# A change to a kernel

A Trainium2 kernel in raw Bass. Each change is traced through the code before it is run; then its result is given, and at the end why.

## The inputs

From the reference program:

~~~python
kernel_name = 'mk_adaln_d2_jaxref_r8_42ce68'
~~~

The reference program's inputs, by name, type and shape:

~~~text
L0_attn_x: float32 [2, 1024, 128]
L0_attn_W_rvk: float32 [384, 128]
L0_attn_W_out: float32 [128, 128]
L0_attn_time_decay: float32 [128]
L0_attn_time_first: float32 [128]
L0_ffn_Wr: float32 [128, 8]
L0_ffn_br: float32 [8]
L0_ffn_W1: float32 [8, 128, 512]
L0_ffn_b1: float32 [8, 512]
L0_ffn_W2: float32 [8, 512, 128]
L0_ffn_b2: float32 [8, 128]
L0_c: float32 [2, 128]
L0_wmod: float32 [128, 768]
L1_attn_time_maa_x: float32 [1, 1, 128]
L1_attn_time_maa_w: float32 [1, 1, 128]
L1_attn_time_maa_k: float32 [1, 1, 128]
L1_attn_time_maa_v: float32 [1, 1, 128]
L1_attn_time_maa_r: float32 [1, 1, 128]
L1_attn_time_maa_g: float32 [1, 1, 128]
L1_attn_maa_w1: float32 [128, 160]
L1_attn_maa_w2: float32 [5, 32, 128]
L1_attn_time_decay: float32 [1, 1, 128]
L1_attn_td_w1: float32 [128, 64]
L1_attn_td_w2: float32 [64, 128]
L1_attn_u: float32 [16, 8]
L1_attn_Wr: float32 [128, 128]
L1_attn_Wk: float32 [128, 128]
L1_attn_Wv: float32 [128, 128]
L1_attn_Wg: float32 [128, 128]
L1_attn_Wo: float32 [128, 128]
L1_attn_ln_g: float32 [128]
L1_attn_ln_b: float32 [128]
L1_ffn_W1: float32 [8, 512, 128]
L1_ffn_W2: float32 [8, 128, 512]
L1_ffn_Wr: float32 [8, 128]
L1_c: float32 [2, 128]
L1_wmod: float32 [128, 768]
~~~

## The kernel

This version passes the check below. Parts that the changes do not touch are left out, as marked.

~~~python
from contextlib import ExitStack
import numpy as np
import concourse.bass as bass
# ... lines 4 to 9 stand in the diff
P = 128
NB = 2
T = 1024
N = NB * T
BLK = 512
NBLK = N // BLK
BPB = T // BLK
# ... lines 17 to 27 left out
HK = 8
EMIX = 32
EDEC = 64
LN_EPS = 1e-5
# ... lines 32 to 37 stand in the diff
C_COND = 12
NCOL = 16
MIXES = ("w", "k", "v", "r", "g")
KVR_PAIR = ((0, 1, 3), (2, 0, 1))
TABLE = ("gelu_and_others", "silu_and_others")
STEP_ACC = 6
T_OUT0, T_LN1, T_ROUTE1 = 15, 18, 34
T_LN2, T_PROJ, PROJ_STEP = 9, 24, 3
T_GN, T_LN3, T_ROUTE3 = 2, 18, 34
def run(parts):
    for _ in parts:
        pass
def between(parts):
    due = [next(parts)]
    def after(step):
        while due[0] is not None and due[0] <= step:
            due[0] = next(parts, None)
    return after
def weave(one, other, ratio):
    for _ in one:
        for _ in range(ratio):
            next(other, None)
    run(other)
def program(nc, x_d, wrvk_d, wout0_d, cols_d, wmod_d, wp_d, b1_d, b2_d, br_d, wr_d,
            maaw1_d, maaw2_d, tdw1_d, tdw2_d, wproj_d, const_d, out_d, gate_d):
    with ExitStack() as ctx:
        def sb(name, shape, dt=F32):
            return ctx.enter_context(nc.sbuf_tensor(name, shape, dt))
        def sem(name):
            return ctx.enter_context(nc.semaphore(name))
# ... lines 68 to 74 left out
        g_hi = sb("g_hi", [P, RING, BLK], F32R)
        g_lo = sb("g_lo", [P, RING, BLK], F32R)
        sel = sb("sel", [P, HK, P], F32R)
        cols = sb("cols", [P, NCOL])
# ... lines 79 to 85 stand in the diff
        cond = sb("cond", [P, 2 * NB])
        one_c = sb("one_c", [P, 2, 2, NB])
        gate = sb("gate", [P, 2, 2, NB])
# ... lines 89 to 100 left out
        wproj = sb("wproj", [P, 5, P])
        consts = sb("consts", [P, 19, P])
        ident = consts[:, 17, :]
# ... lines 104 to 111 stand in the diff
        arena = sb("arena", [P, 26 * T + 8])
        at = [0]
        def view(width):
            a = arena[:, at[0]:at[0] + width]
            at[0] += width
# ... lines 117 to 119 left out
        ln_end = at[0]
# ... lines 121 to 124 left out
        at[0] = ln_end
# ... lines 126 to 131 left out
        A1 = [{k: view(T) for k in ("K", "R", "V", "G", "dec")}]
# ... lines 133 to 135 left out
        at[0] = ln_end
# ... lines 137 to 145 left out
        at[0] = state_end - T
# ... lines 147 to 149 left out
        s_x = [sem(f"x_loaded{i}") for i in range(NBLK)]; s_cols = sem("cols_loaded"); s_den = sem("attn0_denominator"); s_rden = sem("attn0_denominator_inverse"); s_ln = sem("log_taken"); s_small = sem("small_loaded"); s_mod_in = sem("mod_loaded")
        s_a0w = sem("attn0_weights_loaded"); s_const = sem("consts_loaded"); s_a1w = sem("attn1_weights_loaded")
        s_set = sem("constants_set")
        s_modps = sem("mod_products"); s_silu = sem("cond_silu"); s_mod = sem("mod_ready"); s_chain = sem("dve_chain")
        s_mean = sem("ln_mean"); s_xc = sem("ln_centred"); s_sq = sem("ln_squared"); s_var = sem("ln_var")
        s_std = sem("ln_std"); s_dg = sem("ln_inverse_on_diagonal"); s_rs = sem("ln_inverse_spread"); s_ge = sem("gn_inverse_expanded"); s_gr = sem("gn_inverse_spread"); s_h = sem("ln_h"); s_hsp = sem("ln_h_split")
        s_xup = sem("x_updated")
        s_kvr = sem("attn0_products"); s_ev0 = sem("attn0_evacuated"); s_pp = sem("attn0_running_max")
        s_arg = sem("attn0_exp_args"); s_argp = sem("attn0_pool_args"); s_exp = sem("attn0_exps")
        s_e2v = sem("attn0_weighted_values"); s_wkv = sem("attn0_wkv"); s_out0 = sem("attn0_out")
        s_wraw = [sem("w_raw_loaded0"), sem("w_raw_loaded1")]
        s_wsp = sem("w_split"); s_b1 = sem("bias1_placed")
        s_logit = sem("logits"); s_lev = sem("logits_shifted"); s_lexp = sem("logits_exp"); s_gate = sem("gates_ready")
        s_gT = sem("gates_turned"); s_gTs = sem("gates_turned_copied"); s_gdram = sem("gates_in_dram")
        s_g8 = sem("gates_rows_loaded"); s_gbc = [sem("gates_broadcast0"), sem("gates_broadcast1")]
        s_p1 = sem("first_products"); s_act = sem("hidden_activated"); s_lo = sem("hidden_low_part")
        s_p2 = sem("second_products"); s_ev = sem("expert_block_read"); s_bias2 = sem("bias2_products")
        s_mx = sem("attn1_proj_products"); s_mxa = sem("attn1_act_read"); s_mxd = sem("attn1_dve_read")
        s_xmx = sem("attn1_mixed_input"); s_xf = sem("attn1_mix_ready")
        s_ruk = sem("attn1_ruk"); s_dec = sem("attn1_decay"); s_acc = sem("expert_sum"); s_vsp = sem("attn1_v_split"); s_q = sem("attn1_q"); s_y0 = sem("attn1_y0")
# ... lines 170 to 176 stand in the diff
            b, o = i // BPB, (i % BPB) * BLK
            return H[:, b, 1 + o:1 + o + BLK]
        def ln_bank(l, b, i):
            return PP[:, (4 if (l, b) == (0, 1) else 6) + i, :]
        def side(i):
            return PP[:, 6 + i, :]
# ... lines 183 to 185 left out
        JOBS = [("mixA", "act"), ("mixB", "act"), ("Mw", "dve"), ("Mk", "dve"), ("td1", "act"), ("Mv", "dve"),
                ("k", "act"), ("td2", "act"), ("Mr", "dve"), ("v", "act"), ("Mg", "dve"), ("r", "act"), ("g", "act")]
        NACT = sum(r == "act" for _, r in JOBS)
        NDVE = len(JOBS) - NACT
        def read_count(b, idx, i):
            who = JOBS[idx][1]
            before = sum(r == who for _, r in JOBS[:idx])
            jobs = NACT if who == "act" else NDVE
            return (s_mxa if who == "act" else s_mxd), BPB * (jobs * b + before) + i + 1
        def job(name):
            return [n for n, _ in JOBS].index(name)
        ACC_HALF = BPB * (1 + NE)
        @block.sync
        def _(sp):
            sp.dma_start(cols[:], cols_d).then_inc(s_cols, 16)
# ... lines 201 to 221 left out
            def load_g(h, e, p):
# ... lines 223 to 225 left out
                src = gate_d[h, bass.ds(e, 1), :] if not isinstance(e, int) else gate_d[h, e:e + 1, :]
                sp.dma_start(gbc[:, p, :], src.rearrange("o n -> (o n)").partition_broadcast(P)).then_inc(s_gbc[p], 16)
            for h in range(HALVES):
# ... lines 229 to 231 left out
                if h == NB:
                    sp.wait_ge(s_yps, NB * HK)
# ... lines 234 to 247 left out
            for i in range(NBLK):
                sp.wait_ge(s_xup, 3 * NBLK + i + 1)
                sp.dma_start(blk(out_d, i), blk(x, i)).then_inc(s_done, 16)
            sp.wait_ge(s_done, 16 * NBLK)
        @block.gpsimd
        def _(pool):
# ... lines 254 to 266 stand in the diff
                    pool.wait_ge(s_p2, STEPS * (m - 1))
                pool.tensor_tensor(w_hi[:, p, :], w_raw[:, p, :], zero[:, 0:1].broadcast_to([P, 2 * FH]), ALU.add).then_inc(s_wsp, 1)
                pool.wait_ge(s_wsp, 2 * m + 1)
# ... lines 270 to 277 left out
            def attn0_values(b):
# ... lines 279 to 281 left out
                pool.tensor_tensor(A["K"], A["dE2"], A["V"], ALU.mult).then_inc(s_e2v, 1)
                pool.wait_ge(s_exp, 4 * b + 4)
                pool.tensor_tensor(A["p"], A["d2"], A["V"], ALU.mult).then_inc(s_e2v, 1)
# ... lines 285 to 290 left out
            for h in range(HALVES):
# ... lines 292 to 297 left out
                if h == NB - 1:
                    for n in range(NB * HK):
# ... lines 300 to 304 left out
                        pool.tensor_tensor(prod[n % 2], A1[n // HK]["R"], S[n % 2][:, 0:T], ALU.mult).then_inc(s_prod, 1)
        @block.scalar
        def _(act):
            act.dma_start(H[:, :, 1:1 + 6 * P], wmod_d).then_inc(s_mod_in, 16)
# ... lines 309 to 329 stand in the diff
                        act.wait_ge(s_kvr, 3 * b + n + 1)
                        act.activation(A0[b][name], pair(KVR_PAIR[b][n]), func).then_inc(s_ev0, 1)
                act.preload_act_table_set("natural_log_exp_and_others")
                for b in range(NB):
                    A = A0[b]
                    for name, (count, value) in (("dE1", (s_arg, 3 * b + 1)), ("dE2", (s_argp, 2 * b + 1)),
                                                 ("d2", (s_arg, 3 * b + 3)), ("d1", (s_argp, 2 * b + 2))):
                        act.wait_ge(count, value)
                        act.activation(A[name], A[name], ACT.Exp).then_inc(s_exp, 1)
                d, first = A0[0]["dE1"], A0[0]["dE2"]
                act.wait_ge(s_den, 1)
                act.activation(first, d, ACT.Ln).then_inc(s_ln, 1)
# ... lines 342 to 348 stand in the diff
                act.preload_act_table_set(TABLE[h // NB])
            def experts(h, beside=None):
                F = h // NB
                def step(n, s, e):
# ... lines 353 to 357 left out
                    if F == 0:
                        p = (s // STEPS) % 2
                        if s % STEPS == 0:
                            act.activation(b1e[:, p, :], b1[:, bass.ds(e * NC, NC)], ACT.Copy).then_inc(s_b1, 1)
                        act.wait_ge(s_b1, NE * h + e + 1)
                        kw = dict(bias=b1e[:, p, s % NC:s % NC + 1])
                    func = ACT.Gelu if F == 0 else ACT.Silu
# ... lines 365 to 371 left out
                if h == NB:
                    act.wait_ge(s_yps, NB * HK)
                if beside:
                    for i in range(BODIES):
                        body(i)
# ... lines 377 to 391 stand in the diff
                        if name == "mixA":
                            act.activation(blk(mixA[b], i), src, ACT.Tanh).then_inc(s_mxa, 1)
                        elif name == "mixB":
                            act.activation(blk(mixB[b], i)[0:EMIX], src[0:EMIX], ACT.Tanh).then_inc(s_mxa, 1)
# ... lines 396 to 447 stand in the diff
        @block.tensor
        def _(pe):
            pe.wait_ge(s_silu, 1)
# ... lines 451 to 457 left out
            def layer_norm(l, b, t=0):
                k0 = NBLK * l + BPB * b
                yield t
                for i in range(BPB):
                    if l == 0:
                        pe.wait_ge(s_x[BPB * b + i], 16)
                        pe.wait_ge(s_set, 2)
# ... lines 465 to 471 stand in the diff
                        last = pe.matmul(ln_bank(l, b, i)[:, n:n + 1], blk(sq[b], i)[:, n * P:(n + 1) * P],
                                         jmean[:, 0:1], start=True, stop=True)
                    last.then_inc(s_var, 1)
                yield t + 8
                for i in range(BPB):
                    pe.wait_ge(s_dg, k0 + i + 1)
                    pe.matmul(ln_bank(l, b, i), ones[:], blk(sq[b], i), start=True, stop=True).then_inc(s_rs, 1)
# ... lines 479 to 490 left out
            def attn0_out(b, t=0):
# ... lines 492 to 497 left out
                for i in range(BPB):
                    pe.matmul(side(i), wout0[:], blk(A0[b]["p"], i), start=True, stop=True).then_inc(s_out0, 1)
            def route(h, t=0):
                F, b = h // NB, h % NB
                yield t
                pe.wait_ge(s_h, NBLK * (2 * F + 1) + BPB * (b + 1))
                pe.wait_ge(s_small, 16 * 4)
                for n in range(NT):
                    last = pe.matmul(PP[:, 6, n * NE:(n + 1) * NE], H[:, b, 1 + n * P:1 + (n + 1) * P], wr[:, F, :],
                                     start=True, stop=True)
                last.then_inc(s_logit, 1)
                yield t + 11
                pe.wait_ge(s_gate, h + 1)
                pe.wait_ge(s_const, 16)
                pe.transpose(PP[0:NT * NE, 7, 0:P], sm3[:, 5, :, :].rearrange("p t e -> p (t e)"), ident).then_inc(s_gT, 1)
            def stage1(h, i, s):
# ... lines 514 to 522 left out
                if c == 0:
                    pe.wait_ge(s_hsp, 2 * (NBLK * F + k + 1))
# ... lines 525 to 545 left out
            def experts(h, beside=None, joined=False):
                def body(i, last=False):
                    for s in range(BODY):
# ... lines 549 to 551 left out
                        if h < NB and isinstance(i, int) and i == 0 and s == STEP_ACC:
                            pe.wait_ge(s_g8, 16 * (h + 1))
                            for k in range(BPB):
                                pe.matmul(side(k), b2[:], blk(g8, k)[0:NE], start=True, stop=True).then_inc(s_bias2, 1)
# ... lines 556 to 564 left out
            def attn1_proj(b, t=0):
                for idx, (name, reader) in enumerate(JOBS):
                    yield t + PROJ_STEP * idx
                    for i in range(BPB):
                        if idx:
                            pe.wait_ge(*read_count(b, idx - 1, i))
                        rows = P
                        if name in ("mixA", "mixB"):
                            pe.wait_ge(s_xmx, BPB * b + i + 1)
                            lhs, rows = (maaw1[:, 0:P], P) if name == "mixA" else (maaw1[:, P:5 * EMIX], EMIX)
                            src = y0[b]
                        elif name[0] == "M":
                            f = MIXES.index(name[1])
                            if f < 4:
                                pe.wait_ge(*read_count(b, 0, i))
                                lhs, src = maaw2[f * EMIX:(f + 1) * EMIX, :], mixA[b][f * EMIX:(f + 1) * EMIX]
                            else:
                                pe.wait_ge(*read_count(b, 1, i))
                                lhs, src = maaw2g[:], mixB[b][0:EMIX]
                        elif name == "td1":
                            pe.wait_ge(s_xf, BPB * 5 * b + i + 1)
                            lhs, src, rows = tdw1[:], xf[b][0], EDEC
                        elif name == "td2":
                            pe.wait_ge(*read_count(b, job("td1"), i))
                            lhs, src = tdw2[:], td1[b][0:EDEC]
                        else:
                            f = MIXES.index(name)
                            pe.wait_ge(s_xf, BPB * (5 * b + f) + i + 1)
                            lhs, src = wproj[:, {"k": 0, "v": 1, "r": 2, "g": 3}[name], :], xf[b][f % 2]
                        pe.matmul(side(i)[0:rows], lhs, blk(src, i), start=True, stop=True).then_inc(s_mx, 1)
            def attn1_state(b):
                def bonus():
                    pe.wait_ge(s_ruk, b + 1)
                    pe.wait_ge(s_mxa, BPB * NACT * (b + 1))
                    for i in range(BPB):
                        last = pe.matmul(PP[:, 4 + i, :], headones, blk(yy[b], i), start=True, stop=True)
                    last.then_inc(s_q, 1)
                def spread(j):
                    n = b * HK + j
                    pe.wait_ge(s_vsp, 2 * (b + 1))
                    if n >= 2:
                        pe.wait_ge(s_kv, n - 1)
                    for i in range(BPB):
                        at0 = PP[:, 2 * (n % 2) + i, :]
                        pe.matmul(at0, sel[:, j, :], blk(h_lo, BPB * b + i), start=True, stop=False)
                        last = pe.matmul(at0, sel[:, j, :], blk(h_hi, BPB * b + i), start=False, stop=True)
                    last.then_inc(s_vb, 1)
                def gather(j):
                    n = b * HK + j
                    pe.wait_ge(s_prod, n + 1)
                    if j == 0:
                        pe.wait_ge(s_y0, b + 1)
                    for i in range(BPB):
                        last = pe.matmul(PP[:, 4 + i, :], consts[:, HK + j, :], blk(prod[n % 2], i),
                                         start=(j == 0), stop=(j == HK - 1), skip_group_check=True)
                    last.then_inc(s_yps, 1)
                if b:
                    pe.wait_ge(s_y, b)
                spread(0)
                bonus()
                spread(1)
                for j in range(HK):
                    yield
                    if j + 2 < HK:
                        spread(j + 2)
                    gather(j)
            def group_norm(b, t=0):
                heads = P // HK
                yield t
# ... lines 634 to 647 stand in the diff
                        last = pe.matmul(side(i)[:, n * P:(n + 1) * P], blk(yy[b], i)[:, n * P:(n + 1) * P], ident,
                                         start=True, stop=True)
                    last.then_inc(s_gr, 1)
                yield t + 12
                for i in range(BPB):
                    pe.wait_ge(s_yn, BPB * b + i + 1)
                    pe.matmul(side(i), wproj[:, 4, :], blk(y0[b], i), start=True, stop=True).then_inc(s_out1, 1)
            run(layer_norm(0, 0))
            run(layer_norm(0, 1))
            attn0()
            run(attn0_out(0))
            run(layer_norm(1, 0))
            run(route(0))
            for s in range(LOOK):
                stage1(0, 0, s)
            def rest0():
                yield from attn0_out(1, T_OUT0)
                yield from layer_norm(1, 1, T_LN1)
                yield from route(1, T_ROUTE1)
            experts(0, between(rest0()), joined=True)
# ... lines 668 to 684 stand in the diff
                yield from group_norm(1, T_GN)
                yield from layer_norm(3, 1, T_LN3)
                yield from route(3, T_ROUTE3)
# ... lines 688 to 690 left out
        def _(dve):
            chain = [0]
            def link(ins):
                chain[0] += 1
                ins.then_inc(s_chain, 1)
                dve.wait_ge(s_chain, chain[0])
            def col(c):
                return cols[:, c:c + 1]
            dve.wait_ge(s_modps, 1)
            link(dve.tensor_copy(mod[:].rearrange("p l j b -> p (l j b)"), PP[:, 0, 0:2 * 6 * NB]))
            for l in range(2):
                sc, ga = mod[:, l, 1:6:3, :], mod[:, l, 2:6:3, :]
                dve.tensor_scalar(one_c[:, l], sc, 1.0, None, ALU.add).then_inc(s_mod, 1)
                link(dve.tensor_scalar(gate_sgn[:, l], ga, 0.0, 2.0, ALU.is_ge, ALU.mult))
                link(dve.tensor_scalar(gate_sgn[:, l], gate_sgn[:, l], -1.0, None, ALU.add))
                link(dve.tensor_tensor(gate_abs[:, l], gate_sgn[:, l], ga, ALU.mult))
                dve.scalar_tensor_tensor(gate[:, l], gate_abs[:, l], GATE_FLOOR, gate_sgn[:, l], ALU.max, ALU.mult).then_inc(s_mod, 1)
            dve.wait_ge(s_silu, 2)
# ... lines 709 to 729 stand in the diff
                    k = BPB * b + i
                    dve.wait_ge(s_rs, k0 + i + 1)
                    link(dve.scalar_tensor_tensor(blk(xc[b], i), blk(xc[b], i), one_c[:, L, half, b:b + 1],
                                                  ln_bank(l, b, i), ALU.mult, ALU.mult))
                    dve.tensor_scalar(h_blk(k), blk(xc[b], i), mod[:, L, 3 * half, b:b + 1], None, ALU.add).then_inc(s_h, 1)
                    if half:
                        yield t + 11 + 2 * i
                        dve.wait_ge(s_h, k0 + i + 1)
                        dve.tensor_copy(blk(h_hi, k), h_blk(k)).then_inc(s_hsp, 1)
                        dve.wait_ge(s_hsp, 2 * (NBLK * L + k) + 1)
                        dve.tensor_tensor(blk(h_lo, k), h_blk(k), blk(h_hi, k).bitcast(F32), ALU.subtract).then_inc(s_hsp, 1)
            def attn0_exponents(b):
# ... lines 742 to 747 left out
                dve.tensor_tensor_scan(A["pp"][:, 1:T + 1], wdec[:, 0:1].broadcast_to([P, T]), A["K"], NEG_BIG,
                                       ALU.add, ALU.max).then_inc(s_pp, 1)
# ... lines 750 to 752 left out
                dve.scalar_tensor_tensor(A["p"], A["K"], col(C_U0), prev, ALU.add, ALU.max).then_inc(s_arg, 1)
                dve.wait_ge(s_arg, 3 * b + 2)
                dve.scalar_tensor_tensor(A["d2"], A["K"], col(C_U0), A["p"], ALU.add, ALU.subtract).then_inc(s_arg, 1)
            def attn0_denominator(b):
# ... lines 757 to 765 left out
                dve.tensor_tensor(A["dE1"], A["dE1"], A["d2"], ALU.add).then_inc(s_den, 1)
# ... lines 767 to 773 left out
            def attn0_quotient0():
# ... lines 775 to 779 left out
                dve.scalar_tensor_tensor(A["p"], A["d1"], -1.0, A["R"], ALU.mult, ALU.mult).then_inc(s_wkv, 1)
            def attn0_quotient1(t):
# ... lines 782 to 788 left out
                link(dve.tensor_tensor(A["d1"], A["d1"], A["dE1"], ALU.mult))
                yield t + 9
                dve.wait_ge(s_ev0, 6)
                dve.tensor_tensor(A["p"], A["d1"], A["R"], ALU.mult).then_inc(s_wkv, 1)
            def attn0_add(b, t=0):
                yield t
                for i in range(BPB):
                    k = BPB * b + i
                    dve.wait_ge(s_out0, k + 1)
                    dve.scalar_tensor_tensor(blk(x, k), side(i), gate[:, 0, 0, b:b + 1], blk(x, k),
                                             ALU.mult, ALU.add).then_inc(s_xup, 1)
            def over_experts(k):
                return small[:, k, :].unsqueeze(2).broadcast_to([P, NT, NE])
# ... lines 802 to 808 stand in the diff
                else:
                    link(dve.tensor_copy(sm3[:, 0], logits))
                link(dve.tensor_reduce(small[:, 0, :], sm3[:, 0], AX_X, ALU.max))
# ... lines 812 to 814 left out
                link(dve.tensor_reduce(small[:, 1, :], sm3[:, 1], AX_X, ALU.add))
                link(dve.reciprocal(small[:, 2, :], small[:, 1, :]))
                link(dve.tensor_tensor(sm3[:, 0], sm3[:, 1], over_experts(2), ALU.mult))
                def pick(k, onehot):
                    link(dve.tensor_reduce(small[:, k, :], sm3[:, 0], AX_X, ALU.max))
                    link(dve.tensor_tensor(sm3[:, 2], sm3[:, 0], over_experts(k), ALU.is_equal))
                    link(dve.tensor_tensor(sm3[:, 2], sm3[:, 2], ranks, ALU.mult))
# ... lines 822 to 838 left out
                dve.tensor_tensor(gout, sm3[:, 3], sm3[:, 4], ALU.add).then_inc(s_gate, 1)
# ... lines 840 to 850 left out
            def read_block(h, i, r):
# ... lines 852 to 856 left out
                dve.tensor_tensor(etmp[:, r % 2, :], PP[:, 4 + r % 2, :], blk(gbc[:, p, :], r % BPB), ALU.mult).then_inc(s_ev, 1)
            def add_block(h, i, r):
                q = BPB * 2 * i + r
                at = blk(acc, BPB * (h % NB) + r % BPB)
                dve.wait_ge(s_ev, BPB * NE * h + q + 1)
                dve.wait_ge(s_acc, ACC_HALF * h + q + 1)
                dve.tensor_tensor(at, at, etmp[:, r % 2, :], ALU.add).then_inc(s_acc, 1)
            def start_sum(h):
                for k in range(BPB):
                    at = blk(acc, BPB * (h % NB) + k)
                    if h < NB:
                        dve.wait_ge(s_bias2, BPB * h + k + 1)
                        dve.tensor_copy(at, side(k)).then_inc(s_acc, 1)
                    else:
                        dve.memset(at, 0.0).then_inc(s_acc, 1)
            def finish(h):
# ... lines 873 to 876 left out
                for k in range(BPB * b, BPB * (b + 1)):
                    dve.wait_ge(s_acc, ACC_HALF * (h + 1) - BPB + k % BPB + 1)
                    dve.scalar_tensor_tensor(blk(x, k), blk(acc, k), gate[:, F, 1, b:b + 1], blk(x, k),
                                             ALU.mult, ALU.add).then_inc(s_xup, 1)
# ... lines 881 to 903 left out
            def attn1_proj(b, t=0):
                yield t
                for i in range(BPB):
                    h = h_blk(BPB * b + i)
                    hprev = H[:, b, i * BLK:(i + 1) * BLK]
                    dve.wait_ge(s_h, 2 * NBLK + BPB * (b + 1))
                    link(dve.tensor_tensor(blk(xx[b], i), hprev, h, ALU.subtract))
                    dve.scalar_tensor_tensor(blk(y0[b], i), blk(xx[b], i), col(C_MAA), h, ALU.mult, ALU.add).then_inc(s_xmx, 1)
# ... lines 912 to 918 stand in the diff
                        at = blk(xf[b][f % 2], i)
                        if f >= 2:
                            dve.wait_ge(s_mx, BPB * (len(JOBS) * b + users[f - 2]) + i + 1)
                        dve.wait_ge(s_mx, BPB * (len(JOBS) * b + idx) + i + 1)
                        dve.scalar_tensor_tensor(at, side(i), col(C_MAA + 1 + f), blk(xx[b], i), ALU.add,
                                                 ALU.mult).then_inc(s_mxd, 1)
                        dve.wait_ge(*read_count(b, idx, i))
                        dve.tensor_tensor(at, at, h_blk(BPB * b + i), ALU.add).then_inc(s_xf, 1)
                    f += 1
            def attn1_state(b):
                A = A1[b]
                def outer(j):
# ... lines 931 to 934 left out
                    dve.tensor_tensor(kv[b][n % 3], A["K"], pair(n % 2), ALU.mult).then_inc(s_kv, 1)
                def state(j):
# ... lines 937 to 940 left out
                    dve.tensor_tensor_scan(S[n % 2][:, 1:T + 1], A["dec"], kv[b][n % 3], 0.0, ALU.mult,
                                           ALU.add).then_inc(s_S, 1)
                hi, lo = h_hi[:, b * T:(b + 1) * T], h_lo[:, b * T:(b + 1) * T]
                dve.wait_ge(s_mxa, BPB * NACT * (b + 1))
                dve.wait_ge(s_mx, BPB * len(JOBS) * (b + 1))
                dve.wait_ge(s_dec, BPB * (b + 1))
# ... lines 947 to 949 left out
                dve.tensor_copy(hi, A["V"]).then_inc(s_vsp, 1)
                dve.wait_ge(s_vsp, 2 * b + 1)
# ... lines 952 to 958 stand in the diff
                dve.tensor_tensor(y0[b], A["V"], pair(2), ALU.mult).then_inc(s_y0, 1)
                for j in range(HK):
                    yield
                    if j + 1 < HK:
# ... lines 963 to 965 left out
                dve.wait_ge(s_yps, HK * (b + 1))
                dve.wait_ge(s_y0, b + 1)
# ... lines 968 to 991 stand in the diff
                    dve.scalar_tensor_tensor(blk(x, k), side(i), gate[:, 1, 0, b:b + 1], blk(x, k),
                                             ALU.mult, ALU.add).then_inc(s_xup, 1)
            run(layer_norm(0, 0))
            run(layer_norm(0, 1))
            attn0_exponents(0)
            attn0_exponents(1)
            run(attn0_denominator(0))
            run(attn0_numerator(0))
            attn0_quotient0()
            run(attn0_denominator(1))
            run(attn0_add(0))
            run(layer_norm(1, 0))
            run(route(0))
            def rest0():
                yield from attn0_numerator(1, 0)
                yield from attn0_quotient1(3)
                yield from attn0_add(1, T_OUT0 + 1)
                yield from layer_norm(1, 1, T_LN1)
                yield from route(1, T_ROUTE1)
            experts(0, between(rest0()))
            def start1():
                yield from layer_norm(2, 0, T_LN2)
# ... lines 1014 to 1026 stand in the diff
                yield from route(3, T_ROUTE3)
            dve.wait_ge(s_yps, NB * HK)
            experts(2, between(rest1()))
            experts(3, before=finish(2))
            run(finish(3))
def kernel(**inputs):
    import concourse.bacc as _bacc
    from concourse import mybir as _mybir
    from concourse.bass_utils import run_bass_kernel_spmd as _run
# ... lines 1036 to 1039 left out
    cols = np.zeros((P, NCOL), f32)
# ... lines 1041 to 1093 left out
~~~

## The check

Each version is built for the chip and then run in the instruction-level simulator with its race detector on. The run must end, and the outputs must be finite and agree with the reference within bounds. A version can fail by a data race, a semaphore race, a deadlock, NaN or inf, wrong values, a read of memory that it has not written, or a refusal by the build. The simulator fills memory that was never written with NaN and refuses most reads of bytes that still belong to an earlier tile.

## Change 1, to the kernel above

~~~diff
--- before.py
+++ after.py
@@ -4,6 +4,7 @@
 from concourse import mybir
 F32 = mybir.dt.float32
 F32R = mybir.dt.float32r
+I32 = mybir.dt.int32
 ALU = mybir.AluOpType
 ACT = mybir.ActivationFunctionType
 AX_X = mybir.AxisListType.X
@@ -32,6 +33,7 @@
 GN_EPS = 1e-5 * 8 ** 2
 NEG_BIG = -1e38
 GATE_FLOOR = 0.25
+ROOT_START = float(0x5F3759DF)
 C_TD0, C_U0 = 0, 1
 C_MAA = 2
 C_TD1, C_U1, C_LNG, C_LNB = 8, 9, 10, 11
@@ -79,7 +81,6 @@
         wrvk = sb("wrvk", [P, 3 * P])
         wout0 = sb("wout0", [P, P])
         jmean = sb("jmean", [P, P])
-        eps = sb("eps", [P, 2])
         mod = sb("mod", [P, 2, 6, NB])
         gate_abs = sb("gate_abs", [P, 2, 2, NB])
         gate_sgn = sb("gate_sgn", [P, 2, 2, NB])
@@ -104,8 +105,8 @@
         headones = consts[:, 16, :]
         ranks = consts[:, 18, 0:NT * NE].rearrange("p (t e) -> p t e", e=NE)
         ones = sb("ones", [P, P])
-        ln_rs = sb("ln_rs", [P, NBLK, BLK // P])
-        gn_rs = sb("gn_rs", [P, NB, BPB, BLK // P, P // HK])
+        ln_rs = sb("ln_rs", [P, 3, BPB, BLK // P])
+        gn_rs = sb("gn_rs", [P, 3, BPB, BLK // P, P // HK])
         headmean = sb("headmean", [P, P])
         small = sb("small", [P, 12, NT])
         sm3 = sb("sm3", [P, 6, NT, NE])
@@ -170,7 +171,7 @@
         s_vb = sem("attn1_v_spread"); s_kv = sem("attn1_kv"); s_S = sem("attn1_state"); s_prod = sem("attn1_r_state")
         s_yps = sem("attn1_y_added"); s_y = sem("attn1_y"); s_gm = sem("gn_mean"); s_gc = sem("gn_centred")
         s_gs = sem("gn_squared"); s_gv = sem("gn_var"); s_gd = sem("gn_std"); s_yn = sem("attn1_gated")
-        s_out1 = sem("attn1_out"); s_done = sem("out_stored")
+        s_wexp = sem("attn1_decay_rate"); s_G = sem("attn1_output_gate"); s_out1 = sem("attn1_out"); s_done = sem("out_stored")
         def blk(ap, i):
             return ap[:, i * BLK:(i + 1) * BLK]
         def h_blk(i):
@@ -254,13 +255,11 @@
             pool.memset(jmean[:], 1.0 / P).then_inc(s_set, 1)
             pool.memset(ones[:], 1.0).then_inc(s_set, 1)
             pool.memset(zero[:], 0.0).then_inc(s_set, 1)
-            pool.memset(eps[:, 0:1], LN_EPS).then_inc(s_set, 1)
-            pool.memset(eps[:, 1:2], GN_EPS).then_inc(s_set, 1)
             pool.memset(H[:, :, 0:1], 0.0).then_inc(s_set, 1)
             pool.wait_ge(s_const, 16)
             pool.tensor_copy(sel[:], consts[:, 0:HK, :]).then_inc(s_set, 1)
             pool.tensor_scalar(headmean[:], headones, 1.0 / HK, None, ALU.mult).then_inc(s_set, 1)
-            pool.wait_ge(s_set, 8)
+            pool.wait_ge(s_set, 6)
             def split_w(m, p, k):
                 pool.wait_ge(s_wraw[p], 16 * (k + 1))
                 if not (isinstance(m, int) and m < 2):
@@ -309,21 +308,12 @@
             act.wait_ge(s_cols, 16)
             act.activation(cond[:], cols[:, C_COND:C_COND + 2 * NB], ACT.Silu).then_inc(s_silu, 1)
             act.activation(wdec[:], cols[:, C_TD0:C_TD0 + 1], ACT.Exp).then_inc(s_silu, 1)
-            def layer_norm(l, b, t=0, table=None):
+            def layer_norm(l, b, t=0):
                 k0 = NBLK * l + BPB * b
-                yield t + 2
-                act.wait_ge(s_set, 4)
+                yield t + 3
                 for i in range(BPB):
                     act.wait_ge(s_xc, k0 + i + 1)
                     act.activation(blk(sq[b], i), blk(xc[b], i), ACT.Square).then_inc(s_sq, 1)
-                yield t + 4
-                act.preload_act_table_set("sqrt_and_others")
-                for i in range(BPB):
-                    act.wait_ge(s_var, k0 + i + 1)
-                    act.activation(ln_rs[:, BPB * b + i, :], ln_bank(l, b, i)[:, 0:BLK // P], ACT.Sqrt,
-                                   bias=eps[:, 0:1]).then_inc(s_std, 1)
-                if table:
-                    act.preload_act_table_set(table)
             def attn0():
                 for b in range(NB):
                     for n, (name, func) in enumerate((("K", ACT.Copy), ("V", ACT.Copy), ("R", ACT.Sigmoid))):
@@ -342,7 +332,7 @@
                 act.wait_ge(s_ln, 1)
                 act.activation(first, first, ACT.Exp, scale=-1.0).then_inc(s_rden, 1)
             def route(h, t=0):
-                yield t + 2
+                yield t + 3
                 act.preload_act_table_set("exp_and_others")
                 act.wait_ge(s_lev, h + 1)
                 act.activation(sm3[:, 1, :, :], sm3[:, 0, :, :], ACT.Exp).then_inc(s_lexp, 1)
@@ -377,15 +367,11 @@
                 else:
                     with act.Fori(0, BODIES) as i:
                         body(i)
-            def attn1_proj(b, t=0, table=None):
+            def attn1_proj(b, t=0):
                 for idx, (name, reader) in enumerate(JOBS):
-                    yield t + PROJ_STEP * idx + 1
+                    yield t + PROJ_STEP * idx + 2
                     if reader != "act":
                         continue
-                    if name == "td2":
-                        act.preload_act_table_set("exp_and_others")
-                    if name == "g":
-                        act.preload_act_table_set("silu_and_others")
                     for i in range(BPB):
                         src = side(i)
                         act.wait_ge(s_mx, BPB * (len(JOBS) * b + idx) + i + 1)
@@ -396,52 +382,56 @@
                         elif name == "td1":
                             act.activation(blk(td1[b], i)[0:EDEC], src[0:EDEC], ACT.Tanh).then_inc(s_mxa, 1)
                         elif name == "td2":
-                            act.activation(blk(A1[b]["dec"], i), src, ACT.Exp,
-                                           bias=cols[:, C_TD1:C_TD1 + 1]).then_inc(s_mxa, 1)
-                            act.wait_ge(*read_count(b, idx, i))
-                            act.activation(blk(A1[b]["dec"], i), blk(A1[b]["dec"], i), ACT.Exp,
-                                           scale=-1.0).then_inc(s_dec, 1)
+                            act.activation(blk(A1[b]["dec"], i), src, ACT.Copy).then_inc(s_mxa, 1)
                         elif name == "g":
-                            act.activation(blk(A1[b]["G"], i), src, ACT.Silu).then_inc(s_mxa, 1)
+                            act.activation(blk(A1[b]["G"], i), src, ACT.Copy).then_inc(s_mxa, 1)
                         else:
                             act.activation(blk(A1[b][name.upper()], i), src, ACT.Copy).then_inc(s_mxa, 1)
-                    if table and name in ("td2", "g"):
-                        act.preload_act_table_set(table)
-            def group_norm(b, t=0, table=None):
-                yield t + 2
+            def decay(b):
+                act.preload_act_table_set("exp_and_others")
+                for i in range(BPB):
+                    at = blk(A1[b]["dec"], i)
+                    act.wait_ge(*read_count(b, job("td2"), i))
+                    act.activation(at, at, ACT.Exp, bias=cols[:, C_TD1:C_TD1 + 1]).then_inc(s_wexp, 1)
+                for i in range(BPB):
+                    at = blk(A1[b]["dec"], i)
+                    act.wait_ge(s_wexp, BPB * b + i + 1)
+                    act.activation(at, at, ACT.Exp, scale=-1.0).then_inc(s_dec, 1)
+            def gates1(b):
+                act.preload_act_table_set(TABLE[1])
+                for i in range(BPB):
+                    act.wait_ge(*read_count(b, job("g"), i))
+                    act.activation(blk(A1[b]["G"], i), blk(A1[b]["G"], i), ACT.Silu).then_inc(s_G, 1)
+            def group_norm(b, t=0):
+                yield t + 3
                 for i in range(BPB):
                     act.wait_ge(s_gc, BPB * b + i + 1)
                     act.activation(blk(yy[b], i), blk(y0[b], i), ACT.Square).then_inc(s_gs, 1)
-                yield t + 4
-                act.preload_act_table_set("sqrt_and_others")
-                act.wait_ge(s_set, 5)
-                for i in range(BPB):
-                    act.wait_ge(s_gv, BPB * b + i + 1)
-                    act.activation(gn_rs[:, b, i].rearrange("p t h -> p (t h)"), side(i)[:, 0:BLK // HK],
-                                   ACT.Sqrt, bias=eps[:, 1:2]).then_inc(s_gd, 1)
-                if table:
-                    act.preload_act_table_set(table)
             for b in range(NB):
                 run(layer_norm(0, b))
             attn0()
             run(layer_norm(1, 0))
             run(route(0))
             def rest0():
-                yield from layer_norm(1, 1, T_LN1, TABLE[0])
+                yield from layer_norm(1, 1, T_LN1)
                 yield from route(1, T_ROUTE1)
             experts(0, between(rest0()))
             def start1():
-                yield from layer_norm(2, 0, T_LN2, TABLE[0])
-                yield from attn1_proj(0, T_PROJ, TABLE[0])
+                yield from layer_norm(2, 0, T_LN2)
+                yield from attn1_proj(0, T_PROJ)
             experts(1, between(start1()))
+            decay(0)
             run(layer_norm(2, 1))
             run(attn1_proj(1))
+            decay(1)
+            gates1(0)
+            gates1(1)
             run(group_norm(0))
             run(layer_norm(3, 0))
             run(route(2))
             def rest1():
-                yield from group_norm(1, T_GN, TABLE[1])
-                yield from layer_norm(3, 1, T_LN3, TABLE[1])
+                yield from group_norm(1, T_GN)
+                yield from layer_norm(3, 1, T_LN3)
                 yield from route(3, T_ROUTE3)
             experts(2, between(rest1()))
             experts(3)
@@ -465,7 +455,7 @@
                     else:
                         pe.wait_ge(s_xup, k0 - NBLK + i + 1)
                     pe.matmul(ln_bank(l, b, i), jmean[:], blk(x, BPB * b + i), start=True, stop=True).then_inc(s_mean, 1)
-                yield t + 3
+                yield t + 4
                 for i in range(BPB):
                     pe.wait_ge(s_sq, k0 + i + 1)
                     for n in range(BLK // P):
@@ -634,14 +624,14 @@
                 for i in range(BPB):
                     pe.wait_ge(s_y, b + 1)
                     pe.matmul(side(i), headmean[:], blk(yy[b], i), start=True, stop=True).then_inc(s_gm, 1)
-                yield t + 3
+                yield t + 4
                 for i in range(BPB):
                     pe.wait_ge(s_gs, BPB * b + i + 1)
                     for n in range(BLK // P):
                         last = pe.matmul(side(i)[:, n * heads:(n + 1) * heads], blk(yy[b], i)[:, n * P:(n + 1) * P],
                                          headmean[:, 0:P:HK], start=True, stop=True)
                     last.then_inc(s_gv, 1)
-                yield t + 7
+                yield t + 8
                 for i in range(BPB):
                     pe.wait_ge(s_ge, BPB * b + i + 1)
                     for n in range(BLK // P):
@@ -668,17 +658,19 @@
             def start1():
                 yield T_LN2
                 pe.wait_ge(s_a1w, 16 * 6)
-                pe.wait_ge(s_set, 8)
+                pe.wait_ge(s_set, 6)
                 yield from layer_norm(2, 0, T_LN2)
                 yield from attn1_proj(0, T_PROJ)
             experts(1, between(start1()))
-            run(layer_norm(2, 1))
-            run(attn1_proj(1))
-            run(attn1_state(0))
-            run(attn1_state(1))
-            run(group_norm(0))
-            run(layer_norm(3, 0))
-            run(route(2))
+            def join1():
+                yield from layer_norm(2, 1)
+                yield from attn1_proj(1)
+            weave(attn1_state(0), join1(), 2)
+            def normed0():
+                yield from group_norm(0)
+                yield from layer_norm(3, 0)
+                yield from route(2)
+            weave(attn1_state(1), normed0(), 1)
             for s in range(LOOK):
                 stage1(NB, 0, s)
             def rest1():
@@ -709,21 +701,29 @@
             link(dve.tensor_scalar(wdec[:], wdec[:], -1.0, None, ALU.mult))
             dve.wait_ge(s_mod, 4)
             dve.wait_ge(s_const, 16)
+            def inverse_root(at):
+                v, y, w = at
+                link(dve.tensor_scalar(y.bitcast(I32), v.bitcast(I32), -0.5, ROOT_START, ALU.mult, ALU.add))
+                for _ in range(3):
+                    link(dve.scalar_tensor_tensor(w, y, -0.5, v, ALU.mult, ALU.mult))
+                    link(dve.tensor_tensor(w, w, y, ALU.mult))
+                    link(dve.scalar_tensor_tensor(y, w, 1.5, y, ALU.add, ALU.mult))
             def layer_norm(l, b, t=0):
                 half, L = l % 2, l // 2
                 k0 = NBLK * l + BPB * b
-                yield t + 1
+                yield t + 2
                 for i in range(BPB):
                     dve.wait_ge(s_mean, k0 + i + 1)
                     dve.tensor_tensor(blk(xc[b], i), blk(x, BPB * b + i), ln_bank(l, b, i), ALU.subtract).then_inc(s_xc, 1)
                 yield t + 6
                 for i in range(BPB):
-                    k = BPB * b + i
-                    dve.wait_ge(s_std, k0 + i + 1)
-                    link(dve.reciprocal(ln_rs[:, k, :], ln_rs[:, k, :]))
+                    dve.wait_ge(s_var, k0 + i + 1)
+                    link(dve.tensor_scalar(ln_rs[:, 0, i, :], ln_bank(l, b, i)[:, 0:BLK // P], LN_EPS, None, ALU.add))
+                inverse_root([ln_rs[:, n].rearrange("p k t -> p (k t)") for n in range(3)])
+                for i in range(BPB):
                     dve.tensor_tensor(blk(sq[b], i).rearrange("p (t n) -> p t n", n=P),
                                       ident.unsqueeze(1).broadcast_to([P, BLK // P, P]),
-                                      ln_rs[:, k, :].unsqueeze(2).broadcast_to([P, BLK // P, P]),
+                                      ln_rs[:, 1, i, :].unsqueeze(2).broadcast_to([P, BLK // P, P]),
                                       ALU.mult).then_inc(s_dg, 1)
                 for i in range(BPB):
                     yield t + 10 + 2 * i
@@ -802,7 +802,7 @@
             def route(h, t=0):
                 F = h // NB
                 logits = PP[:, 6, 0:NT * NE].rearrange("p (t e) -> p t e", e=NE)
-                yield t + 1
+                yield t + 2
                 dve.wait_ge(s_logit, h + 1)
                 if F == 0:
                     link(dve.tensor_tensor(sm3[:, 0], logits, br[:].unsqueeze(1).broadcast_to([P, NT, NE]), ALU.add))
@@ -912,7 +912,7 @@
                 users = [job(n) for n in ("td1", "k", "v", "r", "g")]
                 f = 0
                 for idx, (name, reader) in enumerate(JOBS):
-                    yield t + PROJ_STEP * idx + 1
+                    yield t + PROJ_STEP * idx + 2
                     if reader != "dve":
                         continue
                     for i in range(BPB):
@@ -952,7 +952,6 @@
                 dve.tensor_tensor(lo, A["V"], hi.bitcast(F32), ALU.subtract).then_inc(s_vsp, 1)
                 if b:
                     dve.wait_ge(s_S, HK * b)
-                    dve.wait_ge(s_gr, BPB * (b - 1)) if b > 1 else None
                 dve.scalar_tensor_tensor(yy[b], A["R"], col(C_U1), A["K"], ALU.mult, ALU.mult).then_inc(s_ruk, 1)
                 outer(0)
                 dve.wait_ge(s_q, b + 1)
@@ -968,24 +967,28 @@
                 dve.tensor_tensor(yy[b], y0[b], pair(2), ALU.add).then_inc(s_y, 1)
             def group_norm(b, t=0):
                 k0 = BPB * b
-                yield t + 1
+                yield t + 2
                 for i in range(BPB):
                     dve.wait_ge(s_gm, k0 + i + 1)
                     dve.wait_ge(s_y, b + 1)
                     dve.tensor_tensor(blk(y0[b], i), blk(yy[b], i), side(i), ALU.subtract).then_inc(s_gc, 1)
-                for i in range(BPB):
-                    yield t + 5 + i
-                    dve.wait_ge(s_gd, k0 + i + 1)
-                    link(dve.reciprocal(gn_rs[:, b, i], gn_rs[:, b, i]))
+                yield t + 6
+                for i in range(BPB):
+                    dve.wait_ge(s_gv, k0 + i + 1)
+                    link(dve.tensor_scalar(gn_rs[:, 0, i].rearrange("p t h -> p (t h)"), side(i)[:, 0:BLK // HK],
+                                           GN_EPS, None, ALU.add))
+                inverse_root([gn_rs[:, n].rearrange("p k t h -> p (k t h)") for n in range(3)])
+                for i in range(BPB):
                     dve.tensor_copy(blk(yy[b], i).rearrange("p (t h k) -> p t h k", h=P // HK, k=HK),
-                                    gn_rs[:, b, i].unsqueeze(3).broadcast_to([P, BLK // P, P // HK, HK])).then_inc(s_ge, 1)
-                for i in range(BPB):
-                    yield t + 9 + i
+                                    gn_rs[:, 1, i].unsqueeze(3).broadcast_to([P, BLK // P, P // HK, HK])).then_inc(s_ge, 1)
+                for i in range(BPB):
+                    yield t + 10 + i
                     dve.wait_ge(s_gr, k0 + i + 1)
+                    dve.wait_ge(s_G, k0 + i + 1)
                     link(dve.scalar_tensor_tensor(blk(y0[b], i), blk(y0[b], i), col(C_LNG), side(i), ALU.mult, ALU.mult))
                     dve.scalar_tensor_tensor(blk(y0[b], i), blk(y0[b], i), col(C_LNB), blk(A1[b]["G"], i), ALU.add,
                                              ALU.mult).then_inc(s_yn, 1)
-                yield t + 13
+                yield t + 14
                 for i in range(BPB):
                     k = BPB * b + i
                     dve.wait_ge(s_out1, k + 1)
@@ -1014,13 +1017,15 @@
                 yield from attn1_proj(0, T_PROJ)
             experts(1, between(start1()), before=finish(0))
             run(finish(1))
-            run(layer_norm(2, 1))
-            run(attn1_proj(1))
-            run(attn1_state(0))
-            run(attn1_state(1))
-            run(group_norm(0))
-            run(layer_norm(3, 0))
-            run(route(2))
+            def join1():
+                yield from layer_norm(2, 1)
+                yield from attn1_proj(1)
+            weave(attn1_state(0), join1(), 2)
+            def normed0():
+                yield from group_norm(0)
+                yield from layer_norm(3, 0)
+                yield from route(2)
+            weave(attn1_state(1), normed0(), 2)
             def rest1():
                 yield from group_norm(1, T_GN)
                 yield from layer_norm(3, 1, T_LN3)
~~~

### Trace

1. Hunks in diff order.
 - `I32` and `ROOT_START` are added.
 - The `eps` tile is dropped.
 - `ln_rs` becomes [P,3,2,4] and `gn_rs` becomes [P,3,2,4,16].
 - Semaphores `s_wexp` and `s_G` are new.
 - Pool: two memsets are gone, and the wait on `s_set` goes 8 to 6.
 - ACT: the Sqrt steps are gone, td2 and g only copy, and `decay` and `gates1` are new.
 - PE: yields shift by one, the `s_set` wait becomes 6, and two `weave` calls replace seven `run` calls.
 - DVE: `inverse_root` is new, layer and group norm use it, yields shift, a dead `s_gr` wait is dropped, an `s_G` wait is added, and two `weave` calls appear.

2. `s_set` count. The increments left are jmean, ones, zero, H, sel and headmean, which makes 6. PE and Pool wait for 6. ACT's waits for 4 and 5 went with `eps`. DVE has no printed wait on it. PE's wait for 2 in layer norm is met by jmean and ones. The totals agree.

3. `inverse_root`. `y = -0.5*bits(v) + 0x5F3759DF` is computed in fp32 and written as int32. The Trainium skill says integer operands are converted and are exact only below 2^24, so the low bits round, which is harmless for a seed. Each round gives w = -0.5·y·v, then w·y, then (w+1.5)·y, which is Newton's step. Three rounds suffice. Every instruction goes through `link`, which waits for its completion, so y and w are never read stale. Slot 0 is filled for both i before the root, and slot 1 is read after it. Each fill reads one PSUM input, which is legal. The one shared copy of `ln_rs` is safe because PE waits for its reader's `s_dg` and DVE then waits for PE's `s_rs` before the next writer. The group norm width is 2·4·16 = 128, and `side(i)[:, 0:64]` matches BLK//HK = 64.

4. `decay(b)`. The first exp waits for the td2 copy through `read_count`. The second waits for `s_wexp` 2b+i+1, and `s_dec` reaches 2(b+1), which is what DVE asks. For g, the copy is followed by the wait on `read_count(b, job("g"), i)`, Silu and then `s_G`. DVE waits `s_G >= k0+i+1` before reading G. These are ordered.

5. PSUM banks under the weave. State uses banks 0-3 for spread and 4-5 for bonus and gather. `ln_bank(2,1)` and `side` use 6-7. There is no overlap. Arena aliases are decided in left-out lines.

6. Does the first weave keep PE and DVE in compatible order? `weave` advances `one` to a yield, then calls `next(other)` twice. PE's `attn1_state(0)` has exactly 8 yields, all printed, so 16 calls on `join1` precede the tail of state, which is `gather(7)`.
 PE calls:
 - #1 reaches `yield t`.
 - #2 does the means, #3 var, and #4 the `s_dg` spread, ending at the projection's first yield.
 - #5 does job 0 (mixA), so #n does job n-5.
 - #16 does job 11, "r".
 Only then comes `gather(7)`, the eighth increment of `s_yps`. Job 12 follows.

7. PE job 11 begins `pe.wait_ge(*read_count(b, idx - 1, i))` with b=1 and idx-1=10. Job 10 is "Mg", read by DVE. NDVE is 5 and four DVE jobs stand before it, so the wait is `s_mxd >= 2*(5+4)+0+1 = 19`. `gather(7)` therefore sits behind DVE's reading of Mg for b=1.

8. DVE calls on `join1`. Layer norm with l=2 has half=0, so its yields are t+2, t+6, t+10 and t+12. The projection has one yield t and then 13.
 - #1 is empty, #2 is xc, and #3 is the root and diagonal.
 - #4 and #5 are the two h blocks.
 - #6 is xx and y0.
 - #7 is job 0, so #n is job n-7.
 - #16 is job 9 and #17 is job 10, Mg.
 With one yield per j in `attn1_state`, 16 calls run before its tail. The tail holds `dve.wait_ge(s_yps, HK * (b + 1))`, which is 8. So DVE waits for `s_yps` 8 before Mg, while PE waits for Mg before making `s_yps` 8. No other engine increments either, so the cycle closes.

9. Could an early start save it? DVE's queue is strict FIFO, and PE starts its matmuls in program order with the wait at the head. `s_mxd` stands at 18 after Mr of b=1 (10 from b=0, 8 from b=1), one short of 19. The cycle holds.

10. DVE's loop has three left-out lines after `if j + 1 < HK:`. Could a yield hide there? Suppose one does. Then about 30 calls fit, and the first weave drains `join1` before the tail. The second weave must then be tested with the same generator. PE's `normed0` gets 8 calls: #1 is empty, #2 gm, #3 gv, #4 gr, #5 out1, #6 mean, #7 var and #8 rs. The logits of `route(2)` thus come after `gather(7)` of b=1, which waits for `s_prod` 16.

11. DVE's `normed0` yields 5 times in group norm (t+2, t+6, t+10, t+11, t+14) and 6 times in layer norm 3, then once at route's t+2. Call #13 waits for `s_logit` 3. With extra yields it would fall near j=3, long before the states that the last products need. PE's logits stand behind `gather(7)`, so that reading also stops. A hidden yield only moves the hang to the second weave.

12. Is an earlier stop possible? Inside the experts calls, PE var is at t+4 after DVE xc at t+2 and ACT at t+3. DVE reads var at t+6, PE spreads at t+8, and DVE reads at t+10. Projection readers at +2 precede the next PE step at +3. T_LN2+12 = 21 is below T_PROJ 24. Nothing there blocks.

13. Weighing. The arithmetic, semaphores and banks of the new root, decay and gates hold on the printed lines. The weave ratios do not fit the two engines' yield counts. PE sits before job 11 of batch 1 at `s_mxd >= 19` and DVE sits at `s_yps >= 8`, on every schedule. An aliasing race through unseen arena lines is only possible and ranks lower. The forecast is a hang.

Verdict before the run: it deadlocks (chance of passing: 7 in 100).

### Result

The version deadlocked.

~~~text
DeadlockException: Deadlock detected!
simulate(): machine quiescent with 12 timeline(s) still parked — deadlock:
  Core 0: DVE waits for PE, PE waits for PL, PL waits for DVE.
  The program has branches, so an instruction said to be still to come may never run.
  Core 0: DVE is stuck at I-6092 (EventSemaphore, just before kernel.py:974): gn_mean (Sem176) is 0 and must be >= 1. PE I-3682 (Matmult, kernel.py:626) would add 1, but comes 3 instructions after I-3678, where PE is stuck; 3 more instructions would add to it.
  Core 0: PE is stuck at I-3678 (EventSemaphore, just before kernel.py:608): attn1_r_state (Sem173) is 8 and must be >= 9. PL I-486 (TensorTensor, kernel.py:304) would add 1, but comes 1 instruction after I-485, where PL is stuck; 7 more instructions would add to it.
  Core 0: PL is stuck at I-485 (EventSema
~~~

## Trying a fix

The first weave finished; batch 1 hangs. PE lacks `attn1_r_state` 9 (it stands at 8) in `gather(0)`; DVE lacks `gn_mean` 1 (it stands at 0), in `group_norm(0)`. The rest, Pool's line, is cut. PE's `weave(attn1_state(1), normed0(), 1)` spends its first call reaching `yield t`, so the `s_gm` matmuls follow `gather(0)`, which needs Pool's product and thus DVE's `state(0)`. DVE's `weave(attn1_state(1), normed0(), 2)` makes two calls at its first yield; the second waits for `s_gm` before `state(0)`. The ratio 2 set this off. DVE's norm steps must trail the states that PE's norm steps need, yet precede the states that need PE's later spreads. Ratio 1 supplies both; the first weave's ratios, equal on both engines, stay.

~~~diff
--- before.py
+++ after.py
@@ -1026,5 +1026,5 @@
                 yield from layer_norm(3, 0)
                 yield from route(2)
-            weave(attn1_state(1), normed0(), 2)
+            weave(attn1_state(1), normed0(), 1)
             def rest1():
                 yield from group_norm(1, T_GN)
~~~

At ratio 1 the `s_gm` read follows `state(0)`, the root `state(1)`, the two gated blocks `state(2)` and `state(3)`, the x update `state(4)`, centring `state(5)` and the next root `state(6)`. Each matches a PE step already reachable, and PE's last spreads get their inputs. The first weave's passing suggests a likely left-out yield before the `s_yps` wait; eight or nine yields both fit. Hidden arena aliases or a race in the overlap remain the main risk. Chance of passing: 77 in 100.

The patched version passed the check.

The pass confirms that ratio 1 on DVE removes the cycle; the patched version was not run on a chip. The patch cures the order and keeps both weaves. DVE now makes one norm call per yield of `attn1_state(1)` instead of two, so more of `normed0` comes after it. That `state(0)` runs after DVE's first yield, like the forecast's extra yield, is inferred, since those lines are left out.

## Why change 1 failed

Rule, from the code: each engine meets its waits in program order, so the issue orders of interleaved generators, taken with the increments that their waits need, must form no cycle across the engines. A chip would hang too, since the cycle is in semaphore waits. Before the change, plain `run` calls put all of `attn1_state(1)` ahead of `group_norm(0)` in both engines' programs, so no wait of `group_norm(0)` could stand in front of a state.

The trace in hindsight. It reached a hang by a wrong cause. Steps 8, 9 and 13 blame the first weave, which the failing run got past; the counts of steps 6 and 7 hold.

Step 8, "16 calls run before its tail", is false: at least 17 ran, so the unprinted lines likely add a yield. Nine yields give 18 calls and fit both runs; eight would fit only the second weave at ratio 1.
Step 9, "The cycle holds", and step 13, "on every schedule", are false: the wait for 19 was met.
Step 10's "about 30 calls" is a guess over left-out lines. With two yields per round, and `state(j)` in round j as inferred, call 9 (Mw) would come before `state(2)`, while PE's call 7, which supplies it, stands behind `gather(2)`; the first weave would have hung.
Step 11 names the right weave but picks call 13 and `s_logit`. The stop is call 2 and `s_gm`.

The failing run settles the doubt about the first weave.

To carry over. When generators are interleaved on several engines, with equal or different ratios, list each engine's issue order from the first call, empty first yields included. Check that no wait pulled forward on one engine needs an increment that another holds behind a wait which only later work of the first engine can meet, directly or through a third engine.
